# A change to a kernel

A Trainium2 kernel in raw Bass. Each change is traced through the code before it is run; then its result is given, and at the end why.

## The inputs

The reference program's inputs, by name, type and shape:

~~~text
x: float32 [4, 512, 128]
ctx_1024: float32 [4, 32, 128]
mask_BxSxS2_bf1: bool [4, 512, 32]
mask_BxS2_bf1: bool [4, 32]
mask_BxS2_ff1: float32 [4, 32]
L0_xattn_qkv_w: float32 [384, 128]
L0_xattn_qkv_b: float32 [384]
L0_xattn_sa_out_w: float32 [128, 128]
L0_xattn_sa_out_b: float32 [128]
L0_xattn_in_proj_w: float32 [384, 128]
L0_xattn_in_proj_b: float32 [384]
L0_xattn_mha_out_w: float32 [128, 128]
L0_xattn_mha_out_b: float32 [128]
L0_xattn_lin1_w: float32 [512, 128]
L0_xattn_lin1_b: float32 [512]
L0_xattn_lin2_w: float32 [128, 512]
L0_xattn_lin2_b: float32 [128]
L0_xattn_ln1_g: float32 [128]
L0_xattn_ln1_b: float32 [128]
L0_xattn_ln2_g: float32 [128]
L0_xattn_ln2_b: float32 [128]
L0_xattn_ln3_g: float32 [128]
L0_xattn_ln3_b: float32 [128]
L0_ffn_w_switch: float32 [128, 8]
L0_ffn_b_switch: float32 [8]
L0_ffn_w1: float32 [8, 128, 512]
L0_ffn_b1: float32 [8, 512]
L0_ffn_w2: float32 [8, 512, 128]
L0_ffn_b2: float32 [8, 128]
L1_xattn_Wq: float32 [128, 128]
L1_xattn_Wkv: float32 [128, 256]
L1_xattn_Wo: float32 [128, 128]
L1_ffn_slot_query: float32 [1, 16, 128]
L1_ffn_d_Wq: float32 [128, 128]
L1_ffn_d_Wk: float32 [128, 128]
L1_ffn_d_Wv: float32 [128, 128]
L1_ffn_d_Wo: float32 [128, 128]
L1_ffn_d_bq: float32 [128]
L1_ffn_d_bk: float32 [128]
L1_ffn_d_bv: float32 [128]
L1_ffn_d_bo: float32 [128]
L1_ffn_c_Wq: float32 [128, 128]
L1_ffn_c_Wk: float32 [128, 128]
L1_ffn_c_Wv: float32 [128, 128]
L1_ffn_c_Wo: float32 [128, 128]
L1_ffn_c_bq: float32 [128]
L1_ffn_c_bk: float32 [128]
L1_ffn_c_bv: float32 [128]
L1_ffn_c_bo: float32 [128]
L1_ffn_e_ln_g: float32 [16, 128]
L1_ffn_e_ln_b: float32 [16, 128]
L1_ffn_e_W1: float32 [16, 128, 512]
L1_ffn_e_b1: float32 [16, 512]
L1_ffn_e_Wg: float32 [16, 128, 512]
L1_ffn_e_bg: float32 [16, 512]
L1_ffn_e_W2: float32 [16, 512, 128]
L1_ffn_e_b2: float32 [16, 128]
L2_xattn_Wq: float32 [64, 128]
L2_xattn_Wk: float32 [64, 128]
L2_xattn_Wv: float32 [64, 128]
L2_xattn_Wout: float32 [128, 64]
L2_ffn_w_g: float32 [128, 8]
L2_ffn_c_fc: float32 [8, 128, 512]
L2_ffn_c_proj: float32 [8, 512, 128]
L3_xattn_wq: float32 [128, 128]
L3_xattn_bq: float32 [128]
L3_xattn_wk: float32 [128, 128]
L3_xattn_bk: float32 [128]
L3_xattn_wv: float32 [128, 128]
L3_xattn_bv: float32 [128]
L3_xattn_wo: float32 [128, 128]
L3_xattn_bo: float32 [128]
L3_ffn_router_w: float32 [8, 128]
L3_ffn_w1: float32 [8, 128, 256]
L3_ffn_b1: float32 [8, 256]
L3_ffn_w2: float32 [8, 256, 128]
L3_ffn_b2: float32 [8, 128]
~~~

## The kernel

This version passes the check below. Parts that the changes do not touch are left out, as marked.

~~~python
from contextlib import ExitStack
import numpy as np
import concourse.bass as bass
from concourse import mybir
ALU = mybir.AluOpType
ACT = mybir.ActivationFunctionType
AX = mybir.AxisListType
F32 = mybir.dt.float32
BF16 = mybir.dt.bfloat16
F32R = mybir.dt.float32r
U8 = mybir.dt.uint8
U32 = mybir.dt.uint32
P = 128
B = 4
S = 512
D = 128
NK = 32
C = S // P
E = 8
SE = 16
SLOTS = 16
EPS = 1e-5
CAP0 = int(0.5 * B * S / E)
CAP2 = int(2 * 1.25 * B * S / E)
CAP2 += CAP2 % 2
SKIP = 1e6
BIG = 1e30
ATT = {
    "L0": dict(H=8, nk=NK, dh=16, scale=16 ** -0.5),
    "L1": dict(H=2, nk=NK, dh=64, scale=64 ** -0.5),
    "CB": dict(H=16, nk=SLOTS, dh=8, scale=8 ** -0.5),
    "L2": dict(H=1, nk=NK, dh=64, scale=64 ** -0.5),
    "L3": dict(H=16, nk=NK, dh=8, scale=8 ** -0.5),
}
for _a in ATT.values():
    _a["PD"] = _a["H"] * _a["dh"]
    _a["R"] = _a["H"] * _a["nk"]
    _a["RB"] = min(P, _a["R"])
    _a["G"] = _a["R"] // _a["RB"]
    _a["hb"] = _a["RB"] // _a["nk"]
    _a["cpu"] = min(C, 512 // _a["R"])
    _a["nu"] = C // _a["cpu"]
    _a["at_once"] = 2
BY_DIM = ("L0", "CB", "L3")
def attention(n):
    a = ATT[n]
    return ([("score", n, u) for u in range(a["nu"])] + [("maxima", n)]
            + [("prob", n, g) for g in range(0, a["G"], a["at_once"])] + [("mix", n)])
def folded(n):
    return [("fscore", n), ("fsoft", n), ("turn", "soft", ATT[n]["H"], None, None), ("fout", n)]
def banks_used(q):
    return ATT[q[1]]["at_once"] if q[0] == "prob" else 1 if q[0] == "up" else 0
SEQ0 = [("stats", None, "x"), ("scale", "xn"), ("fuse",), ("turn", "xn", D, None, None), ("keys",), ("out", "L0so"),
        ("stats", "out", "r"), ("scale", "xn"), ("turn", "xn", D, "1", "mo"), ("heads",), ("project", "L0q"), ("round",),
        *attention("L0"),
        ("out", "L0o"),
        ("stats", "out", "r"), ("scale", "xn"), ("turn", "xn", D, "2", "l2"), *[("up", f) for f in range(4)], ("down",),
        ("stats", "out", "r"), ("scale", "x3"), ("gain",), ("stats", "x3", "x"), ("scale", "xs"),
        ("turn", "xs", D, None, None), ("router", "wr0"),
        ("choose", "m0"), ("count", "m0"), ("place", "m0")]
SEQ1 = [("stats", "m0", "x"), ("scale", "xn"), ("turn", "xn", D, None, None), *folded("L1"),
        ("stats", "out2", "x"), ("scale", "xn"), ("turn", "xn", D, None, "CB"), ("project", "Dk"), ("values",),
        ("dscore", 0), ("dscore", 1), ("dturn", 0), ("dturn", 1), ("daverage",)]
SEQ2 = [("project", "CBq"), *attention("CB"), ("out", "CBo"),
        ("stats", "out", "x"), ("scale", "xn"), ("turn", "xn", D, None, None), *folded("L2"),
        ("stats", "out2", "x"), ("scale", "xs"), ("turn", "xs", D, None, None), ("router", "wr2"),
        ("choose", "m2"), ("count", "m2"), ("place", "m2")]
SEQ3 = [("stats", "m2", "x"), ("scale", "xn"), ("turn", "xn", D, None, "L3"), ("project", "L3q"), *attention("L3"),
# ... lines 69 to 74 stand in the diff
    stages = [make[name](*how) if name in make else None for name, *how in seq]
    for step in range(len(stages) + B - 1):
        for t in reversed(range(B)):
            if 0 <= step - t < len(stages) and stages[step - t]:
                stages[step - t](t)
SQUARES = [("L0v", 128), ("L0so", 128), ("L0q", 128), ("L0k", 128), ("L0mv", 128), ("L0o", 128),
           ("L0l1", 512), ("L0l2", 512),
           ("L1q", 128), ("L1k", 128), ("L1v", 128), ("L1o", 128),
           ("L2q", 128), ("L2k", 64), ("L2v", 64),
           ("L3q", 128), ("L3k", 128), ("L3v", 128), ("L3o", 128),
           ("Dq", 128), ("Dk", 128), ("Dv", 128), ("Do", 128),
           ("CBq", 128), ("CBk", 128), ("CBv", 128), ("CBo", 128),
           ("wr0", 8), ("wr2", 8), ("wr3", 8)]
COLUMNS = [("L0bv", 1), ("L0bq", 1), ("L0bk", 1), ("L0bl1", 4), ("L3bq", 1), ("L3bk", 1),
           ("Dbq", 1), ("Dbk", 1), ("Dbv", 1), ("CBbq", 1), ("CBbk", 1),
           ("m0b1", 32), ("m3b1", 16), ("g1", 1), ("b1", 1), ("g2", 1), ("b2", 1), ("sqT", 16),
           ("ctxT", 128)]
ROWS = [("so_b", 128), ("g1", 128), ("b1", 128), ("mo_b", 128), ("g2", 128), ("b2", 128),
        ("l2_b", 128), ("g3", 128), ("b3", 128), ("L0mvb", 128), ("L3vb", 128), ("L3ob", 128),
        ("CBvb", 128), ("CBob", 128), ("Dob", 128), ("sw_b", 8)]
CONSTS = [("ident", 128), ("tri", 128), ("ones", 128), ("first", 8), ("base0", 8), ("base2", 8), ("tokid", 16), ("pos", 5), ("chunk", C), ("parity", 2)]
for _n, _a in ATT.items():
    CONSTS += [(_n + "_dim", _a["H"])]
for _n in BY_DIM:
    CONSTS += [(_n + "_of", ATT[_n]["hb"] * ATT[_n]["dh"]), (_n + "_sel", ATT[_n]["hb"])]
NEGS = [(_n, ATT[_n]["R"]) for _n in BY_DIM]
QK = SE // 4
QT = P + B
def slot_row(e, b):
    return 32 * (e % 4) + B * (e // 4) + b
def slot_rows(a):
    out = np.zeros((P,) + a.shape[1:], np.float32)
    for e in range(SE):
        for b in range(B):
            out[slot_row(e, b)] = a[e]
    return out
def places(fields):
    at, out = 0, {}
    for name, n in fields:
        out[name] = (at, at + n)
        at += n
    return out, at
SQ_AT, SQ_N = places(SQUARES)
COL_AT, COL_N = places(COLUMNS)
ROW_AT, ROW_N = places(ROWS)
CON_AT, CON_N = places(CONSTS)
NEG_AT, NEG_N = places(NEGS)
ROW_1 = ROW_AT["b1"][1]
def constants():
    out = np.zeros((P, CON_N), np.float32)
    p = np.arange(P)
    out[:, slice(*CON_AT["ident"])] = np.eye(P)
    out[:, slice(*CON_AT["tri"])] = p[:, None] <= p[None, :]
    out[:, slice(*CON_AT["ones"])] = 1.0
    out[:, slice(*CON_AT["first"])] = E - np.arange(E)
    out[:, slice(*CON_AT["base0"])] = CAP0 * np.arange(E) - 1 - SKIP
    out[:, slice(*CON_AT["base2"])] = CAP2 * np.arange(E) - 1 - SKIP
    out[:, slice(*CON_AT["tokid"])] = p[:, None] + P * np.arange(B * C)
    out[:, slice(*CON_AT["pos"])] = p[:, None] + P * np.arange(5)
    out[:, slice(*CON_AT["parity"])] = p[:, None] // NK % 2 == np.arange(2)
    out[:, slice(*CON_AT["chunk"])] = (p[:, None] // E) % C == np.arange(C)
    for n in BY_DIM:
        a = ATT[n]
        out[:, slice(*CON_AT[n + "_of"])] = p[:, None] // a["nk"] == np.arange(a["hb"] * a["dh"]) // a["dh"]
        sel = p[:, None] // a["nk"] == np.arange(a["hb"])
        out[:, slice(*CON_AT[n + "_sel"])] = np.where(sel, 1.0, 0.0)
    for n, a in ATT.items():
        out[:, slice(*CON_AT[n + "_dim"])] = (p[:, None] // a["dh"]) == np.arange(a["H"])
    return out
def head_signs():
    out = np.zeros((16, NEG_N), np.float32)
    for n in BY_DIM:
        a = ATT[n]
        of = np.arange(a["R"])[None, :] // a["nk"] == np.arange(a["H"])[:, None]
        out[:a["H"], slice(*NEG_AT[n])] = np.where(of, -1.0, 0.0)
    return out
def build(nc, ins, out):
    ctx = ExitStack()
    with ctx:
        def sb(name, shape, dt=F32):
# ... lines 155 to 240 left out
        tri = sb("tri", [P, P], BF16)
        ones = sb("ones", [P, P], BF16)
# ... lines 243 to 280 left out
        tok_d = {"m0": nc.dram_tensor("tok0", (E * CAP0, D + 1), F32, kind="Internal").ap(),
                 "m2": nc.dram_tensor("tok2", (E * CAP2, D + 1), F32, kind="Internal").ap()}
        res_d = {"m0": nc.dram_tensor("res0", (B * S, D), F32, kind="Internal").ap(),
                 "m2": nc.dram_tensor("res2", (2 * B * S, D), F32, kind="Internal").ap()}
        ps = [ctx.enter_context(nc.psum_tensor(f"ps{i}", [P, 512], F32)) for i in range(8)]
# ... lines 286 to 297 left out
        idx_ready, sent = sem("idx_ready"), sem("sent")
# ... lines 299 to 305 left out
        back = tile_sems("back")
# ... lines 307 to 344 left out
        def bc(ap, shape, axes):
            for i in axes:
                ap = ap.unsqueeze(i)
            return ap.to_broadcast(shape)
        units0 = {"m0": 0, "m2": 4 * E, "m3": 4 * E + 8 * E}
# ... lines 350 to 363 left out
        PLACED = {"m0": dict(cap=CAP0, eg=4, ranks=1), "m2": dict(cap=CAP2, eg=1, ranks=2)}
# ... lines 365 to 379 left out
        def stores(name, experts):
            before = 0 if name == "m0" else 16 * PLACED["m0"]["nb"] * E // 2
            return before + 16 * PLACED[name]["nb"] * experts
        @block.sync
        def _(sp):
# ... lines 385 to 392 left out
            moe_load(sp, "m0", moe_w, 512, ld_m0)
            sp.wait_ge(zeroed, 1)
            for name, a in PLACED.items():
                nb = E * a["nb"]
                sp.dma_start(tok_d[name].rearrange("(p b) d -> p b d", b=nb), bc(zero[:, :], [P, nb, D + 1], [1])).then_inc(cleared, 16)
                nb = a["ranks"] * B * C
                sp.dma_start(res_d[name].rearrange("(p b) d -> p b d", b=nb), bc(zero[:, 0:D], [P, nb, D], [1])).then_inc(cleared, 16)
# ... lines 400 to 417 left out
            def placed_traffic(name, k):
                a = PLACED[name]
                g0 = 0 if name == "m0" else PLACED["m0"]["groups"]
                sp.wait_ge(sent, 16 * B * C * (1 if name == "m0" else 3))
# ... lines 422 to 429 left out
                for t in range(B):
                    for q in range(a["ranks"]):
                        rows = slice(q * B * S + t * S, q * B * S + (t + 1) * S)
                        sp.dma_start(yg[:, q, C * t:C * t + C, :], res_d[name][rows, :].rearrange("(c p) d -> p c d", p=P)).then_inc(back[t], 16)
            for q in range(RING):
                slot_load(q)
            placed_traffic("m0", 0)
# ... lines 437 to 453 left out
        def _(pe):
# ... lines 455 to 524 left out
            def score(name, u):
# ... lines 526 to 529 left out
                def stage(t):
# ... lines 531 to 538 left out
                    for i in range(cpu):
                        o = ps[2 * t + u % 2][:, i * R:(i + 1) * R]
                        if name == "L3":
                            mm(o, row0_r[:, :].to_broadcast([P, P]), bc(m3r[:, t, :], [P, H, NK], [1]), start=True, stop=False)
# ... lines 543 to 649 left out
                        last = nc.tensor.transpose(ps[2 * t + 1 - g][:, cols(c)], big[:, g, t, cols(c)], ident)
                    last.then_inc(dp_mm[t], 1)
                return stage
            def daverage():
                def stage(t):
                    pe.wait_ge(dp_sb[t], 2)
                    o = ps[2 * t][:, 0:2 * P]
                    for c in range(C):
                        last = mm(o, r[:, C * t + c, :], probs_T(t, c), start=c == 0, stop=c == C - 1)
                    last.then_inc(da_mm, 1)
                return stage
            def scale(where):
                n["normed"] += 1
            def count(name):
                k = 0 if name == "m0" else 1
                def stage(t):
                    pe.wait_ge(oh_ready, 4 * k + t + 1)
                    o = ps[2 * t][:, 0:C * E]
                    mm(o, tri[:, :], oh[:, C * t:C * t + C, :].rearrange("p a b -> p (a b)"), start=True, stop=False)
                    for c in range(C * t + C - 1):
                        later = min(C, C * t + C - 1 - c)
                        last = mm(o[:, (C - later) * E:], ones[:, :], bc(oh[:, c, :], [P, later, E], [1]),
                                  start=False, stop=c == C * t + C - 2)
                    last.then_inc(cum_mm, 1)
                return stage
            def fuse():
                def stage(t):
                    if t == 0:
                        pe.wait_ge(ld_vo, 16)
                        pe.wait_ge(ld_c, 32)
                        mm(ps[7][:, 0:D], W("L0v"), W("L0so"), start=True, stop=True)
                        mm(ps[7][:, D:2 * D], V("L0bv").to_broadcast([P, P]), W("L0so"), start=True, stop=True).then_inc(fuse_mm, 1)
                return stage
            def keys():
                def stage(t):
                    if t == 0:
                        pe.wait_ge(ld_w, 16)
                        pe.wait_ge(fused, 2)
                        prepare("L0", keys_in)
                return stage
            make = dict(turn=turn, project=project, fuse=fuse, keys=keys, out=out_tokens, up=up, down=down, score=score, maxima=maxima, prob=prob,
                        mix=mix, fscore=fscore, fsoft=fsoft, fout=fout, router=router, values=values, dscore=dscore, dturn=dturn,
                        daverage=daverage, count=count, scale=scale)
            def prepare(name, keys):
                a = ATT[name]
                k = KV[name]
                pe.wait_ge(kv_rep, k + 1)
                kb_, vb_ = (6, 7) if name == "L0" else (0, 1)
                mm(ps[kb_][0:a["PD"], 0:B * a["nk"]], W(name + "k"), keys, start=True, stop=True).then_inc(k_mm, 1)
                wv = W("L0mv") if name == "L0" else W(name + "v")
                for b in range(B):
                    last = mm(ps[vb_][0:a["RB"], b * a["PD"]:(b + 1) * a["PD"]], rep[:, b, 0:a["RB"]], wv,
                              start=True, stop=True)
                last.then_inc(v_mm, 1)
                if name != "L0":
                    pe.wait_ge(k_sb, k + 1)
                    pe.wait_ge(v_sb, k + 1)
            def fold_weights():
                for i, (w, m) in enumerate((("L1k", P), ("L1v", P), ("L2k", 64), ("L2v", 64))):
                    last = mm(ps[0][0:m, cols(i)], W(w), keys_in, start=True, stop=True)
                last.then_inc(f_mm, 1)
                pe.wait_ge(f_sb, 1)
                low, high = slice(0, 64), slice(64, P)
                mm(ps[1][:, cols(0)], W("L1q")[low, :], kf_t[low, cols(0)], start=True, stop=True)
                mm(ps[2][:, cols(0)], W("L1q")[high, :], kf_t[high, cols(0)], start=True, stop=True)
                mm(ps[1][:, cols(1)], W("L2q")[low, :], kf_t[low, cols(1)], start=True, stop=True)
                for b in range(B):
                    mm(ps[3][:, cols(b)], vf_t["L1"][:, b, :, :, :].rearrange("p c h k -> p (c h k)"), W("L1o"), start=True, stop=True)
                for b in range(B):
                    last = mm(ps[4][:, cols(b)], vf_t["L2"][:, b, :, :].rearrange("p c k -> p (c k)"), wout2[:, :], start=True, stop=True)
                last.then_inc(f_mm, 1)
                pe.wait_ge(f_sb, 2)
            def count_second():
                nb = B * C
                for c in range(nb):
                    mm(ps[2][:, 0:(nb + 1) * E], ones[:, :], bc(oh[:, c, :], [P, nb + 1, E], [1]), start=c == 0, stop=False)
                pe.wait_ge(oh_ready, 2 * B + 1)
                o = ps[2][:, E:(nb + 1) * E]
                mm(o, tri[:, :], oh[:, nb:2 * nb, :].rearrange("p a b -> p (a b)"), start=False, stop=False)
                for c in range(nb - 1):
# ... lines 730 to 735 stand in the diff
                mm(o, low, x_high_, start=False, stop=True).then_inc(h_mm, 1)
            def placed(name, k, loaded, bias, prepares):
                a = PLACED[name]
                nb, gb, eg, N = a["nb"], a["gb"], a["eg"], a["N"]
                if name == "m2":
                    pe.wait_ge(idx_ready, 2 * B)
                    count_second()
                pe.wait_ge(idx_ready, B if name == "m0" else 2 * B + 1)
                if name == "m0":
                    mm(ps[2][:, 0:SLOTS], W("Dq"), V("sqT", 0, SLOTS), start=True, stop=True).then_inc(dq_mm, 1)
                    pe.wait_ge(qblk_ready, 1)
# ... lines 747 to 752 stand in the diff
                    pe.wait_ge(split, 8)
                def turn_group(g):
                    done = sum(1 for q in range(g + 1) if q % 2 == g % 2) + sum(1 for q in range(g0) if q % 2 == g % 2)
                    pe.wait_ge(g_ld[g % 2], 16 * done)
                    if g >= 1:
                        pe.wait_ge(gT_s, g0 + g)
                    for b in range(gb):
                        last = nc.tensor.transpose(ps[b // 4][:, cols(b % 4)], xg[:, g % 2, b * (D + 1):b * (D + 1) + D], ident)
                    last.then_inc(gT_m, 1)
                    n["g"] += 1
                def hidden(e):
                    g = e // eg
                    pe.wait_ge(gT_s, g0 + g + 1)
                    at = (e % eg) * a["cap"]
                    for f in range(4):
                        for j in range(a["pieces"]):
                            u = n["h"] - h0
                            if u >= 4:
                                pe.wait_ge(h_act, n["h"] - 3)
                            tokens = slice(at + j * N, at + (j + 1) * N)
                            if name == "m2":
                                high, low = w1_high[name][:, e, cols(f)], w1_low[name][:, e, cols(f)]
                                product(ps[2 + u % 4][:, 0:N], high, low, xg_high[:, g % 2, tokens], xg_low[:, g % 2, tokens])
                            else:
                                mm(ps[2 + u % 4][:, 0:N], moe_w[:, e, cols(f)], xgT[:, g % 2, tokens],
                                   start=True, stop=True).then_inc(h_mm, 1)
                            n["h"] += 1
                    if e % eg == eg - 1 and g + 2 < a["groups"]:
                        turn_group(g + 2)
                    return n["h"]
                def results(e, units):
                    pe.wait_ge(h_act, units)
                    if e >= 2 or (e >= 1 and nb > 4):
                        pe.wait_ge(gy_sb, k * E + e - (1 if nb <= 4 else 0))
                    for b in range(nb):
                        o = ps[6 + (b // 4 if nb > 4 else e % 2)][:, cols(b % 4)]
                        for f in range(4):
                            last = mm(o, hid[:, e % 2, f, cols(b)], moe_w[:, e, 512 + P * f:512 + P * f + P],
                                      start=f == 0, stop=f == 3 and bias is None)
                        if bias is not None:
                            last = mm(o, ident[0:E, e:e + 1].to_broadcast([E, P]), bias[:, :], start=False, stop=True)
                    last.then_inc(gy_mm, 1)
                turn_group(0)
                turn_group(1)
                units = hidden(0)
                for e in range(E):
                    nxt = hidden(e + 1) if e + 1 < E else None
                    results(e, units)
                    units = nxt
            def mixture(w, F, loaded, bias):
                FC = F // P
                pe.wait_ge(oh_ready, 2 * B + 2)
                pe.wait_ge(split, 16)
                def hidden(i):
                    e, t = divmod(i, B)
                    if e == 0:
                        pe.wait_ge(x_low, t + 1)
                    for f in range(FC):
                        if i * FC + f >= 6:
                            pe.wait_ge(h_act, n["h"] - 5)
                        product(ps[(i * FC + f) % 6][:, :], w1_high["m3"][:, e, cols(f)], w1_low["m3"][:, e, cols(f)],
                                qTR[:, t, :], xnR[:, t, :])
                        n["h"] += 1
                    return n["h"]
                def outputs(i, units):
                    pe.wait_ge(h_act, units)
                    pe.wait_ge(y_used, B + i - 1)
                    e = i // B
                    for c in range(C):
                        for f in range(FC):
                            last = mm(ps[7 - i % 2][:, cols(c)], big[:, f, i % B, cols(c)],
                                      w[:, e, F + P * f:F + P * f + P], start=f == 0, stop=f == FC - 1)
                    last.then_inc(y_mm, 1)
                units = [hidden(i) for i in range(B)]
                pe.wait_ge(gate_ready, 1)
                nc.tensor.transpose(ps[6][:, 0:P], gate[:, :, :].rearrange("p a b -> p (a b)"), ident).then_inc(gT_mm, 1)
                pe.wait_ge(loaded, 32 * E)
                pe.wait_ge(gT_sb, 1)
                for t in range(B):
                    if t >= 2:
                        pe.wait_ge(y_used, t - 1)
                    mine = slice(C * E * t, C * E * (t + 1))
                    mm(ps[7 - t % 2][:, :], gateT[mine, :], bias[mine, :, :].rearrange("p c d -> p (c d)"),
                       start=True, stop=True).then_inc(gb_mm, 1)
                for i in range(E * B):
                    outputs(i, units[i])
                    if i + B < E * B:
                        units.append(hidden(i + B))
            def slot_experts():
                pe.wait_ge(att_ready, B)
                mm(ps[0][:, 0:D], attT[:, :], W("Do"), start=True, stop=True).then_inc(slot_mm, 1)
                pe.wait_ge(slot_rows, 1)
                nc.tensor.transpose(ps[1][:, 0:P], hrow, ident).then_inc(slot_mm, 1)
                pe.wait_ge(slot_rows, 2)
                def unit(j):
                    q = j // 3
                    if j % 3 == 0:
                        pe.wait_ge(ld_e[q % SLOT_BUFS], 48 * (q // SLOT_BUFS + 1))
                    return slot_w(q)[:, 512 * (j % 3):512 * (j % 3) + 512]
                quad = lambda j: slice(32 * j, 32 * j + 32)
                for i in range(2 * SE):
                    k, gated, j = i // 8, i // 4 % 2, i % 4
                    e = 4 * k + j
                    last = mm(ps[3 + gated][quad(j), :], hTm[:, quad(e)], unit(i), start=k == 0, stop=k == QK - 1)
                    if i == 2 * SE - 1:
                        last.then_inc(slot_mm, 1)
                    elif i % 3 == 2:
                        last.then_inc(ey_use, 1)
                pe.wait_ge(slot_rows, 3)
                for f in range(4):
                    last = nc.tensor.transpose(ps[6][:, cols(f)], uu[:, cols(f)], ident)
                last.then_inc(slot_mm, 1)
                pe.wait_ge(slot_rows, 4)
                for k in range(QK):
                    w = [unit(2 * SE + 4 * k + j) for j in range(4)]
                    for f in range(4):
                        for j in range(4):
                            last = mm(ps[5][quad(j), 0:D], uTm[:, f, quad(4 * k + j)], w[j][:, cols(f)],
                                      start=k == 0 and f == 0, stop=k == QK - 1 and f == 3)
                    last.then_inc(ey_use, 1)
                pe.wait_ge(slot_rows, 5)
                nc.tensor.transpose(ps[7][:, 0:P], orow[:, :], ident).then_inc(slot_mm, 1)
                pe.wait_ge(slot_rows, 6)
# ... lines 876 to 885 stand in the diff
        def _(act):
            A = nc.scalar.activation
            n = dict(turn=0, proj=0, blk=0, h=0, moe=0, norm=0, scale=0, smax=0, soft=0)
            def turn(src, width, affine, fold):
                k = n["turn"]
                n["turn"] += 1
                def stage(t):
                    act.wait_ge(turned, 4 * k + t + 1)
                    if affine:
                        A(xT[:, t, :], ps[2 * t][:, :], ACT.Identity, bias=V("b" + affine), scale=V("g" + affine)).then_inc(xT_ready, 1)
                    elif src == "soft":
                        A(big[:, 0, t, 256:256 + P * width], ps[2 * t][:, 0:P * width], ACT.Identity).then_inc(xT_ready, 1)
                    else:
                        A(xT[:, t, :], ps[2 * t][:, :], ACT.Identity).then_inc(xT_ready, 1)
                        if k == LAST_TURN:
                            A(qTR[:, t, :], ps[2 * t][:, :], ACT.Identity).then_inc(x_high, 1)
                return stage
            def project(name):
                k = n["proj"]
                n["proj"] += 1
                bias = {"L0q": "L0bq", "Dk": "Dbk", "CBq": "CBbq", "L3q": "L3bq"}.get(name)
                def stage(t):
                    act.wait_ge(proj_mm, 4 * k + t + 1)
                    A(qT[:, t, :], ps[2 * t + 1][:, :], ACT.Identity, bias=V(bias) if bias else 0.0).then_inc(proj_ready, 1)
                    if name in ("L0q", "CBq", "L3q"):
                        A(qR[:, t, :], ps[2 * t + 1][:, :], ACT.Identity,
                          bias=V(bias) if bias else 0.0).then_inc(qR_ready, 1)
                return stage
            def prob(name, g0):
                a = ATT[name]
                RB, m = a["RB"], a["at_once"]
                blk = n["blk"]
                n["blk"] += m
                def stage(t):
                    if name == "L3":
                        act.wait_ge(masks, 1)
                    bias = m3c[:, t:t + 1] if name == "L3" else 0.0
                    for g in range(g0, g0 + m):
                        act.wait_ge(blk_mm[t], blk + g - g0 + 1)
                        A(big[0:RB, g, t, :], ps[2 * t + 1 - g % 2][0:RB, :], ACT.Exp, bias=bias, scale=a["scale"]).then_inc(blk_sb[t], 1)
                return stage
            def fsoft(name):
                smax, f = n["smax"], n["soft"]
                n["soft"] += 1
                def stage(t):
                    act.wait_ge(s_max[t], smax)
                    A(soft(name, t), soft(name, t), ACT.Exp, scale=ATT[name]["scale"]).then_inc(f_exp, 1)
                return stage
            def counted(name, u=None):
                n["smax"] += 1
            def up(f):
                blk = n["blk"]
                n["blk"] += 1
                def stage(t):
                    act.wait_ge(blk_mm[t], blk + 1)
                    A(big[:, f, t, :], ps[2 * t + 1 - f % 2][:, :], ACT.Relu, bias=V("L0bl1", f)).then_inc(blk_sb[t], 1)
                return stage
            def dscore(g):
                blk = n["blk"]
                n["blk"] += 1
                def stage(t):
                    act.wait_ge(dmax[t], g + 1)
                    A(big[:, g, t, :], ps[2 * t + 1 - g][:, :], ACT.Exp, bias=dm[:, t, g:g + 1],
                      scale=ATT["CB"]["scale"], accum_out=dsum[:, t, g:g + 1]).then_inc(blk_sb[t], 1)
                return stage
            def dturn(g):
                def stage(t):
                    act.wait_ge(dp_mm[t], g + 1)
                    A(big[:, 2 + g, t, :], ps[2 * t + 1 - g][:, :], ACT.Identity).then_inc(dp_sb[t], 1)
                return stage
            def stats(added, dst):
                n["norm"] += 1
                return None
            def scale(where):
                k, norm = n["scale"], n["norm"]
                n["scale"] += 1
                src = r if norm in (2, 3, NORM_X3) else x
                dst = {"xn": xn, "xs": xs, "x3": xn}[where]
                def stage(t):
                    act.wait_ge(nm_ready, 4 * k + t + 1)
# ... lines 966 to 1021 left out
            placed("m0", 0, ACT.Relu, "m0b1")
# ... lines 1023 to 1035 left out
        def _(dve):
# ... lines 1037 to 1045 left out
            def stats(added, dst):
# ... lines 1047 to 1051 left out
                def stage(t):
# ... lines 1053 to 1055 left out
                    if added == "out":
                        dve.wait_ge(out_mm, 4 * out_k + t + 1)
                        bank = ps[2 * t + 1]
                        if out_k == 0 and t == 0:
                            dve.wait_ge(fused, 2)
                        before = d[:, tt, :] if out_k else bc(ROW("so_b"), [P, C, D], [1])
                        link(v.tensor_tensor(d[:, tt, :], before, bank[:, :].rearrange("p (c d) -> p c d", c=C), ALU.add))
# ... lines 1063 to 1121 left out
            def fscore(name):
                n["smax"] += 1
                smax, H = n["smax"], ATT[name]["H"]
                def stage(t):
                    dve.wait_ge(s_mm[t], smax)
                    s_ = ps[2 * t + 1][:, 0:C * ATT[name]["R"]].rearrange("p (c h k) -> p c h k", c=C, h=H)
                    mask = bc(madd_t[:, t, :, :], [P, C, H, NK], [2]) if name == "L1" else bc(madd2[:, t, :], [P, C, H, NK], [1, 1])
# ... lines 1129 to 1131 left out
                    v.tensor_tensor(soft(name, t), soft(name, t), bc(top, [P, C, H, NK], [3]), ALU.subtract).then_inc(s_max[t], 1)
                return stage
            def fsoft(name):
                f, H = n["soft"], ATT[name]["H"]
                n["soft"] += 1
                def stage(t):
# ... lines 1138 to 1141 left out
                    v.tensor_tensor(soft(name, t), soft(name, t), bc(total, [P, C, H, NK], [3]), ALU.mult).then_inc(tok_ready, 1)
# ... lines 1143 to 1154 left out
            def router(name):
                k = n["lg"]
                n["lg"] += 1
                def stage(t):
                    dve.wait_ge(lg_mm, 4 * k + t + 1)
                    s_ = ps[2 * t + 1][:, 0:C * E].rearrange("p (c e) -> p c e", e=E)
                    if name == "wr0":
                        link(v.tensor_tensor(lg[:, chunks(t), :], s_, bc(ROW("sw_b"), [P, C, E], [1]), ALU.add))
# ... lines 1163 to 1184 left out
            def daverage():
                def stage(t):
# ... lines 1187 to 1189 left out
                    link(v.tensor_tensor(pair[:, :, :], ps[2 * t][:, 0:2 * P].rearrange("p (h s) -> p h s", h=SE),
                                         bc(K("CB_dim"), [P, SE, SLOTS], [2]), ALU.mult))
# ... lines 1192 to 1195 left out
            def first_largest(src, dst, kk):
                m = kk.stop - kk.start
                link(v.tensor_reduce(gm[:, kk], src, AX.X, ALU.max))
                link(v.tensor_tensor(gt[:, kk, :], src, bc(gm[:, kk], [P, m, E], [2]), ALU.is_equal))
                link(v.tensor_tensor(gt[:, kk, :], gt[:, kk, :], bc(K("first"), [P, m, E], [1]), ALU.mult))
                link(v.tensor_reduce(gs[:, kk], gt[:, kk, :], AX.X, ALU.max))
                v.tensor_tensor(dst, gt[:, kk, :], bc(gs[:, kk], [P, m, E], [2]), ALU.is_equal).then_inc(oh_ready, 1)
            def places(counted, kk, capacity, base):
# ... lines 1204 to 1207 left out
                link(v.tensor_tensor(g, counted, bc(K(base), [P, m, E], [1]), ALU.add))
# ... lines 1209 to 1215 left out
            def place(name):
                k = 0 if name == "m0" else 1
                def stage(t):
                    dve.wait_ge(cum_mm, 4 * k + t + 1)
                    places(ps[2 * t][:, 0:C * E].rearrange("p (c e) -> p c e", e=E), chunks(t), PLACED[name]["cap"],
                           "base0" if name == "m0" else "base2")
                return stage
            def prepared(name):
# ... lines 1224 to 1240 left out
                if b:
                    v.tensor_tensor(o, i_, bc(ROW(b)[0:RB, :], [RB, B, PD], [1]), ALU.add).then_inc(v_sb, 1)
# ... lines 1243 to 1252 left out
            def keys():
                def stage(t):
# ... lines 1255 to 1257 left out
                    if t == B - 1:
# ... lines 1259 to 1261 left out
                        v.tensor_copy(tri[:, :], K("tri"))
                        v.tensor_copy(ones[:, :], K("ones"))
# ... lines 1264 to 1266 left out
            def fold_weights():
# ... lines 1268 to 1272 left out
                for c in range(2):
                    v.tensor_tensor(vf_t["L1"][:, :, c, :, :], bc(part(1, P), [P, B, 2, NK], [2]),
                                    bc(K("L1_dim"), [P, B, 2, NK], [1, 3]), ALU.mult)
                v.tensor_copy(vf_t["L2"], bc(part(3, 64), [64, B, C, NK], [2])).then_inc(f_sb, 1)
# ... lines 1277 to 1285 left out
            def second_largest():
                v.scalar_tensor_tensor(out=lg2[:, :, :], in0=oh[:, 0:nb, :], scalar=-BIG, in1=lg[:, :, :],
                                       op0=ALU.mult, op1=ALU.add)
                v.tensor_tensor(ga[:, :, :], lg[:, :, :], bc(gm[:, :], [P, nb, E], [2]), ALU.subtract).then_inc(gate_e, 1)
                n["two"] += 1
            def evacuate(name, k):
                a = PLACED[name]
                nb_, gb_, eg = a["nb"], a["gb"], a["eg"]
                g0 = 0 if name == "m0" else PLACED["m0"]["groups"]
# ... lines 1295 to 1328 left out
            def fetched(name, t):
                ranks = PLACED[name]["ranks"]
                dve.wait_ge(back[t], 16 * (1 if name == "m0" else 3))
# ... lines 1332 to 1361 left out
            v.tensor_tensor(qblk[:, :, :], bc(dqT[:, :], [P, SE, SLOTS], [1]), bc(K("CB_dim"), [P, SE, SLOTS], [2]),
# ... lines 1363 to 1372 left out
            evacuate("m0", 0)
            dve.wait_ge(sent, 16 * nb)
# ... lines 1375 to 1418 left out
            link(v.tensor_tensor(lg2[:, :, :], lg2[:, :, :], bc(gs[:, :], [P, nb, E], [2]), ALU.mult))
# ... lines 1420 to 1425 left out
            v.tensor_tensor(b2_blocks, bc(b2m3[:, :], [P, C, D], [1]), bc(K("chunk"), [P, C, D], [2]), ALU.mult)
# ... lines 1427 to 1437 left out
            link(v.tensor_tensor(ga[:, :, :], ga[:, :, :], bc(gs[:, :], [P, nb, E], [2]), ALU.mult))
# ... lines 1439 to 1442 left out
            v.tensor_tensor(gate[:, :, :], lg2[:, :, :], bc(gs[:, :], [P, nb, E], [2]), ALU.mult).then_inc(gate_ready, 1)
# ... lines 1444 to 1447 left out
        def _(pool):
# ... lines 1449 to 1470 left out
            def turn(src, width, affine, fold):
# ... lines 1472 to 1476 left out
                def stage(t):
# ... lines 1478 to 1480 left out
                    over = lambda ap: bc(ap, [P, C, D], [1])
# ... lines 1482 to 1493 left out
            def gain():
                k = n["scale"] - 1
                def stage(t):
# ... lines 1497 to 1499 left out
                    g_.tensor_tensor(xn[:, tt, :], xn[:, tt, :], bc(ROW("g3"), [P, C, D], [1]), ALU.mult).then_inc(x3_gain, 1)
                return stage
            def up(f):
                if f != 1:
                    return None
                def stage(t):
                    tt = slice(C * t, C * t + C)
                    g_.tensor_tensor(x[:, tt, :], x[:, tt, :], bc(ROW("b3"), [P, C, D], [1]), ALU.add).then_inc(b3_in, 1)
# ... lines 1508 to 1527 left out
            def send(name, j):
                g_.indirect_dma_start(out=tok_d[name], out_offset=bass.IndirectOffsetOnAxis(ap=to_slot[:, j:j + 1], axis=0),
                                      in_=xs[:, j % (B * C), :], in_offset=None, bounds_check=E * PLACED[name]["cap"] - 1,
                                      oob_is_err=False).then_inc(sent, 16)
            def place(name):
                k = 0 if name == "m0" else 1
# ... lines 1534 to 1540 left out
            def repeat(name, keys):
# ... lines 1542 to 1545 left out
                g_.tensor_copy(rep[:, :, 0:a["RB"]].rearrange("p b (h k) -> p b h k", h=a["hb"]),
                               bc(keys, [P, B, a["hb"], a["nk"]], [2])).then_inc(kv_rep, 1)
            def keys_by_heads(name):
# ... lines 1549 to 1552 left out
                for b in range(B):
                    i = g_.tensor_tensor(KB[name][0:PD, b, :].rearrange("p (h k) -> p h k", h=H),
                                     bc(kts[0:PD, b * nk:(b + 1) * nk], [PD, H, nk], [1]),
                                     bc(K(name + "_dim")[0:PD, :], [PD, H, nk], [2]), ALU.mult)
                i.then_inc(kb_ready, 1)
            def values_by_heads(name):
# ... lines 1559 to 1564 left out
                i = g_.tensor_tensor(over(VB[name]), over(vr[:, :, :]), bc(sel, [P, B * G, a["hb"], dh], [1, 3]), ALU.mult)
# ... lines 1566 to 1597 left out
            deliver("m0", 0)
# ... lines 1599 to 1613 left out
            pool.wait_ge(sent, 16 * 3 * B * C)
# ... lines 1615 to 1617 left out
def kernel(**inputs):
# ... lines 1619 to 1657 left out
    given = {
        "x": i["x"], "con": constants(), "neg": head_signs(),
        "sq": np.concatenate([squares[k] for k, _ in SQUARES], axis=1), "wout2": T(i["L2_xattn_Wout"]),
        "col": np.concatenate([columns[k] for k, _ in COLUMNS], axis=1),
        "row": np.concatenate([rows[k] for k, _ in ROWS])[None, :],
# ... lines 1663 to 1682 left out
~~~

## The check

Each version is built for the chip and then run in the instruction-level simulator with its race detector on. The run must end, and the outputs must be finite and agree with the reference within bounds. A version can fail by a data race, a semaphore race, a deadlock, NaN or inf, wrong values, a read of memory that it has not written, or a refusal by the build. The simulator fills memory that was never written with NaN and refuses most reads of bytes that still belong to an earlier tile. The race detector takes semaphore waits and drains, with what follows from them, as order. Queue order serves between TensorE's matmuls and transposes, except in the row-tile case below; on another engine it does not order a compute instruction's write after an earlier compute instruction's read, whatever the distance. It also counts as data races, when nothing orders them, two engines on one PSUM bank and 32-partition quadrant, reads included; two matmuls from different row tiles of one tiling mode into one bank and quadrant; and two Pool instructions in which different Q7 cores both read or both write the same 16 partitions, the cores being counted from each operand's start partition. A wait on an engine's compute instruction covers its earlier compute instructions. Most reads of SBUF or PSUM bytes last written under another tensor's name are refused, padding included.

## Change 1, to the kernel above

~~~diff
--- before.py
+++ after.py
@@ -69,6 +69,7 @@
         ("out", "L3o"), ("stats", "out", "x"), ("scale", "xn"), ("turn", "xn", D, None, None), ("router", "wr3")]
 NORM_X3 = 4
 ACT_SHARE = 2
+BUSY = 14
 LAST_TURN = sum(q[0] == "turn" for q in SEQ0 + SEQ1 + SEQ2 + SEQ3) - 1
 TURNS_TO_SLOTS = sum(q[0] == "turn" for q in SEQ0 + SEQ1)
 def wavefront(make, seq):
@@ -730,6 +731,9 @@
                     last = mm(o[:, (c + 1) * E:], ones[:, :], bc(oh[:, nb + c, :], [P, nb - 1 - c, E], [1]),
                               start=False, stop=c == nb - 2)
                 last.then_inc(cum_mm, 1)
+            def keep_busy(bank, times):
+                for _ in range(times):
+                    mm(bank[:, :], ones[:, :], bc(tri[:, :], [P, C, P], [1]), start=True, stop=True)
             def product(o, high, low, x_high_, x_low_):
                 mm(o, high, x_high_, start=True, stop=False)
                 mm(o, high, x_low_, start=False, stop=False)
@@ -747,6 +751,8 @@
                     fold_weights()
                 for att in prepares:
                     prepare(att, keys_in)
+                pe.wait_ge(sent, 16 * (B * C if name == "m0" else 3 * B * C))
+                keep_busy(ps[7], BUSY // 2 + 2)
                 g0, h0 = n["g"], n["h"]
                 pe.wait_ge(loaded, 32 * E)
                 if name == "m2":
@@ -876,10 +882,14 @@
                 prepare("CB", oT[:, :, :].rearrange("p b s -> p (b s)"))
             wavefront(make, SEQ0)
             placed("m0", 0, ld_m0, b2m0, [])
+            pe.wait_ge(back[0], 16)
+            keep_busy(ps[2], BUSY)
             wavefront(make, SEQ1)
             slot_experts()
             wavefront(make, SEQ2)
             placed("m2", 1, ld_m2, None, ["L3"])
+            pe.wait_ge(back[0], 16 * 3)
+            keep_busy(ps[2], BUSY)
             wavefront(make, SEQ3)
             mixture(w3, 256, ld_m3, b2_blocks)
         @block.scalar
~~~

### Trace

1. The diff, hunk by hunk.
   - `BUSY = 14` is a new constant.
   - `keep_busy(bank, times)` issues full-bank matmuls, `ones` stationary and `tri` broadcast as moving, with `start=True, stop=True` and no increment.
   - In `placed`, PE waits on `sent` for 256 (m0) or 768 (m2), then issues 14 // 2 + 2 = 9 matmuls into `ps[7]`.
   - After each `placed`, PE waits on `back[0]` for 16 (m0) or 48 (m2), then issues 14 matmuls into `ps[2]`.

2. Operand legality. `ones` and `tri` are `[P, P]` BF16. `bc(tri[:, :], [P, C, P], [1])` gives [128, 4, 128], so 512 moving columns. The output is [128, 512] F32, 2 KiB, exactly one bank, which is the Trainium skill's PSUM limit for a matmul. A 3-D broadcast operand against a 2-D output already occurs in `count` (`bc(oh[:, c, :], [P, later, E], [1])`). Values are sums of 128 zeros and ones, hence finite.

3. Are `tri` and `ones` written before the first read? DVE writes both in `keys`, under `t == B - 1`. PE then passes `pe.wait_ge(oh_ready, 4 * k + t + 1)` in `count`, and that increment sits on a later DVE instruction in `first_largest`. The wait covers the copies. No printed line rewrites either tensor.

4. `ps[7]` at m0: can another engine still be reading it? Only t = 3 of the wavefront uses it (2·3+1 = 7). The late stages are `router`, read by DVE as `ps[2 * t + 1][:, 0:C * E]`, then `choose`, then `count`/`place` in `ps[6]`. `count` at t = 3 makes PE wait for `oh_ready` 4, raised by DVE after that router read. `dq` uses `ps[2]` and `fold_weights` uses banks 0 to 4, so neither touches bank 7.
   At m2 the same chain holds with `oh_ready` 8. `count_second` writes `ps[2]`, and `prepare("L3")` writes banks 0 and 1. Nothing is left reading bank 7.

5. After those nine matmuls, `results` writes `ps[7]`: for m0 (CAP0 = 128, one block) at e = 1, 3, …; for m2 (CAP2 = 640, five blocks) at b = 4. These are PE writes in queue order, each column group opening with `start=f == 0`. A cleared or set has_written bit from the filler is therefore reset. DVE reads only after `gy_mm`, which covers the filler as well.

6. Could the `sent` wait stall for ever? Sixteen sends of 16 make 256 for m0, and 32 more make 768. Pool's closing `pool.wait_ge(sent, 16 * 3 * B * C)` agrees with that total. SP waits for the same values in `placed_traffic` before the group loads, and PE's `turn_group(0)` waits on `g_ld`, fed by those loads. Between the new wait and `turn_group(0)` PE issues the nine filler matmuls, waits (`loaded`, `split`) and increments nothing. The new wait thus asks for nothing that PE did not already need at that place. The second-rank sends need `count_second`, issued earlier. Could a different set of increments meet 256? The m2 sends need later PE work, so no; 768 is the full total.

7. `ps[2]` after `placed`: the last users are the hidden units, `ps[2 + u % 4]`. For e = 0, `results(0, units)` waits for the first units; a middle expert likewise; at e = 7, `pe.wait_ge(h_act, units)` carries the count returned by `hidden(7)`, so every unit is evacuated. The rotation `pe.wait_ge(h_act, n["h"] - 3)` confirms that unit u−4 is covered by count u−3. Older readers are closed too: the `dq` block by `qblk_ready`, folding by `f_sb` 2, and the second count by `idx_ready` 2B+1. `turn_group` stays in banks 0 and 1 (four or five blocks).

8. `back[0]`: m0 has one rank, so one DMA and 16; m2 adds two, reaching 48. `fetched` waits for the same 16 and 48 on DVE. Could PE be needed in between? The returned rows depend on `results`, all issued already. PE's first stage in SEQ1 and SEQ3 is `turn`, which depends on normalised rows built from the fetched ones, so `back[0]` was already upstream. The m2 loads need PE work past the first wait, so 16 cannot be met by them, and 48 is the whole sum.

9. What follows on `ps[2]`: `turn` at t = 1 transposes into it from PE, in order, and ACT reads only after `turned`. All filler matmuls span 128 rows, so no pair of small row tiles arises. `n["h"]`, `n["g"]` and every semaphore count are unchanged.

10. Weighing: no fault was found. The body of `mm` and some Pool lines are left out, which leaves slight doubt. The riskiest access is the `ps[2]` filler after `placed`, closed by `pe.wait_ge(h_act, units)` in the last `results`. The forecast is that the version passes with its results unchanged.

Verdict before the run: it passes the check (chance of passing: 93 in 100).

### Result

The version passed the check. It also gave the right result on a Trainium2 chip.

## Why change 1 passed

A near version failed with a semaphore race:

~~~text
SemaphoreRace: PE (I-688) waits for semaphore $125 sent >= 224, which can be met by Pool (I-5757) (incremented it to 16), Pool (I-5760) (incremented it to 32), Pool (I-5763) (incremented it to 48), Pool (I-5766) (incremented it to 64), Pool (I-5770) (incremented it to 80), Pool (I-5773) (incremented it to 96), Pool (I-5776) (incremented it to 112), Pool (I-5779) (incremented it to 128), Pool (I-5783) (incremented it to 144), Pool (I-5786) (incremented it to 160), Pool (I-5789) (incremented it to 176), Pool (I-5792) (incremented it to 192), Pool (I-5796) (incremented it to 208), Pool (I-5799) (incremented it to 224) and also by Pool (I-5763) (incremented it to 48), Pool (I-5766) (incremented  [cut]
~~~

From that version to this one:

~~~diff
--- before.py
+++ after.py
@@ -752,6 +752,6 @@
                 for att in prepares:
                     prepare(att, keys_in)
-                pe.wait_ge(sent, 16 * (B * C - 2 if name == "m0" else 3 * B * C - 2))
-                keep_busy(ps[7], BUSY)
+                pe.wait_ge(sent, 16 * (B * C if name == "m0" else 3 * B * C))
+                keep_busy(ps[7], BUSY // 2 + 2)
                 g0, h0 = n["g"], n["h"]
                 pe.wait_ge(loaded, 32 * E)
~~~

The easiest place to break was the new PE wait on `sent`. All sends raise that one semaphore by 16 each. For m0, B * C = 16 sends give 256, so `pe.wait_ge(sent, 16 * (B * C if name == "m0" else 3 * B * C))` asks for every one of them. At m2 it asks for 768, all 48. The m2 sends need PE work that comes after the first wait, so each value can be met in one way only.

The near version waited for 16 * (16 - 2) = 224. The message shows that value being met by the fourteen increments from I-5757 to I-5799, "and also by" a set beginning at I-5763: any fourteen of sixteen unordered DMAs would do. Its m2 wait, 16 * 46 = 736, likely has the same fault; the message does not name it. The drop from 14 to 9 filler matmuls plays no part in the message.

The deciding rule is in the message. The Trainium skill's DMA page supports it: with several DMAs in flight on one semaphore, an intermediate count does not tell which have landed.

The filler's banks are free: the `oh_ready` chain precedes `ps[7]`, and `pe.wait_ge(h_act, units)` of the last expert precedes `ps[2]`.

The trace in hindsight. Step 6 decided it: it asked whether another set of increments could reach 256, and answered with the full totals 256 and 768, which is the very point where the near version failed.

Step 4 has a false line: "Only t = 3 of the wavefront uses it". `fuse` writes `ps[7]` at t == 0, and `keys` at t == 0 calls `prepare("L0", keys_in)` with `vb_` = 7. Both lie far before the filler, so the conclusion stands.

Steps 5, 6 and 7 lean partly on left-out lines: the evacuation after `gy_mm`, the group loads feeding `g_ld`, and the reads behind `f_sb` and `idx_ready`. The pass settles these in the simulator, and the doubt about the body of `mm`; the separate chip run was also right.

To carry over. When a wait is added on a semaphore that several DMAs in flight raise, check that every increment its value does not count is ordered after the wait or after the increments it counts; otherwise the count can be met by different sets of them.
